# A change to a kernel

A Trainium2 kernel in raw Bass. Each change is traced through the code before it is run; then its result is given, and at the end why.

## The inputs

From the reference program:

~~~python
kernel_name = 'mk_decoder_preln_d1_seqx_r4_251c52'
~~~

The reference program's inputs, by name, type and shape:

~~~text
x: float32 [4, 1024, 256]
ctx_1024: float32 [4, 77, 256]
L0_attn_qkv_w: float32 [768, 256]
L0_attn_qkv_b: float32 [768]
L0_attn_proj_w: float32 [256, 256]
L0_attn_proj_b: float32 [256]
L0_xattn_Wk: float32 [256, 256]
L0_xattn_Wv: float32 [256, 256]
L0_xattn_bv: float32 [256]
L0_xattn_Wq: float32 [256, 256]
L0_xattn_bq: float32 [256]
L0_xattn_Wo: float32 [256, 256]
L0_xattn_bo: float32 [256]
L0_ffn_norm_weight: float32 [256]
L0_ffn_router_w: float32 [8, 256]
L0_ffn_router_b: float32 [8]
L0_ffn_fc1_w: float32 [8, 1024, 256]
L0_ffn_fc1_b: float32 [8, 1024]
L0_ffn_fc2_w: float32 [8, 256, 1024]
L0_ffn_fc2_b: float32 [8, 256]
~~~

## The kernel

This version passes the check below. Parts that the changes do not touch are left out, as marked.

~~~python
import numpy as np
from contextlib import ExitStack
import concourse.bass as bass
from concourse import mybir
from concourse.alu_op_type import AluOpType as ALU
ACT = mybir.ActivationFunctionType
AX = mybir.AxisListType
F32 = mybir.dt.float32
BF16 = mybir.dt.bfloat16
I32 = mybir.dt.int32
F32R = mybir.dt.float32r
P = 128
B, L, C = 4, 1024, 256
T = B * L
H, D = 16, 16
SK = 77
E, FF = 8, 1024
CAP = T // E
KC = C // P
CH = 512
NT = CH // P
G = 4
NG = H // G
KT = L // P
# ... lines 25 to 28 left out
VW = 32
EPS = 1e-5
MAGIC = float(0x5F3759DF)
CW = ("wp", "wk", "wv", "wq", "wo", "wr", "bp", "bo", "nw", "br", "bv", "bq")
class Chain:
    def __init__(self, eng, sem, base):
        self.eng, self.sem, self.base, self.n = eng, sem, base, 0
    def __call__(self, ins):
        ins.then_inc(self.sem, 1)
        self.n += 1
        self.eng.wait_ge(self.sem, self.base + self.n)
def turns(eng, turn, n):
    turn(0)
    with eng.Fori(1, n) as i:
# ... lines 43 to 50 left out
def rsqrt(v, step, y, x, t):
    guess(v, step, y, x, t)
    for _ in range(3):
        newton(v, step, y, x, t)
def statistics(v, step, x, st, mv, ve, scale=1.0, eps=EPS):
    for t in range(NT):
        ins = v.bn_stats(st[:, t, :], x[:, t, :])
        if t == NT - 1:
            step(ins)
    v.memset(ve, 0.0)
    for t in range(NT):
        ins = v.bn_aggr(mv[:, t, :], st[:, t, :])
# ... lines 63 to 69 stand in the diff
        sem = lambda n: ctx.enter_context(nc.semaphore(n))
# ... lines 71 to 103 stand in the diff
        s_pa = sem("a_leading_part")
        s_pb = sem("a_trailing_part")
        s_v0 = sem("a_v_filled")
        s_dch = sem("a_dve_step")
        s_pch = sem("a_pool_step")
        block = ctx.enter_context(nc.Block())
        def after(eng, s, n):
            if n > 0:
                eng.wait_ge(s, n)
        def store_v(sp, c):
            i, h = c // 2, c % 2
            sp.dma_start(vst[i][:, NT * h:NT * h + NT, :],
                         vsb[:, h].rearrange("p t h d -> p t (h d)")).then_inc(s_vs[h], 16)
        def store_qk(sp, c):
            i, h = c // 2, c % 2
            half = slice(CH * h, CH * h + CH)
            for f in range(4):
                for m in (1, 0):
                    dst = (qst, kst)[f // 2][i][8 * (f % 2):8 * (f % 2) + 8, 16 * m:16 * m + 16, half]
                    sp.dma_start(dst, parts[:, f, m, half].bitcast(F32)).then_inc(s_qs[h], 16)
        def last_stores(sp):
# ... lines 125 to 142 stand in the diff
                if c == J - 4:
                    for h in range(2):
                        sp.wait_ge(s_vs[h], 16)
                        sp.wait_ge(s_qs[h], 128)
                    sp.wait_ge(s_clear0, 4)
                if J - 4 <= c < J - 1:
                    load_group(sp, *group0, qst, kst, vst, 0, 0, part=c - J + 4)
        @block.scalar
# ... lines 151 to 168 stand in the diff
                    after(act, s_qs[c % 2], 128 * (c // 2))
                act.wait_ge(s_rt, n + 1)
                at = slice(CH * (c % 2) + P * t, CH * (c % 2) + P * t + P)
                nc.scalar.activation(parts[:, :, 0, at], ps[:, 6 + n % 2, :].rearrange("p (f n) -> p f n", f=4),
# ... lines 173 to 194 stand in the diff
        def _(dve):
            v = nc.vector
# ... lines 197 to 229 stand in the diff
                dve.wait_ge(s_pa, n + 1)
# ... lines 231 to 255 stand in the diff
            for n, a in enumerate(group0[:2]):
# ... lines 257 to 266 stand in the diff
                    ss = sn[:, n % KT, u::2].unsqueeze(1).to_broadcast([P, 2 * H, D // 2])
# ... lines 268 to 273 stand in the diff
        def _(pe):
            mm = nc.tensor.matmul
# ... lines 276 to 281 stand in the diff
                                  is_transpose=True, start=True, stop=True)
# ... lines 283 to 295 stand in the diff
                pe.wait_ge(s_rot, n + 1)
                after(pe, s_pb, n - 1)
                for f in range(4):
                    last = mm(ps[:, 6 + q, P * f:P * f + P], rot[:, c % 2, t, P * f:P * f + P], ident[:],
                              is_transpose=True, start=True, stop=True)
# ... lines 301 to 307 stand in the diff
                    project(NT * c + t)
                    if NT * c + t >= LAG:
                        rotated(NT * c + t - LAG)
                    if t == 1 and c + 1 < J:
# ... lines 312 to 317 stand in the diff
    for r in range(2):
        g.memset(a[HR * r + RZ:HR * r + HR, :, :].bitcast(F32), 0.0).then_inc(s, 1)
        pool.wait_ge(s, n + r + 1)
def load_group(sp, q, k, v, s_ld, qst, kst, vst, b, g, part=None):
    for s in range(2):
        if part not in (None, s):
            continue
        heads = slice(G * g + s, G * g + G, 2)
        for dst, src, runs in ((q, qst, ((0, 0, 16), (16, 0, 32))), (k, kst, ((0, 0, 32), (32, 0, 16)))):
            for to, lo, n in runs:
                sp.dma_start(dst[HR * s + to:HR * s + to + n, :, :].bitcast(F32),
                             src[b][heads][:, lo:lo + n, :].rearrange("h r n -> r h n")).then_inc(s_ld, 16)
    if part in (None, 2):
# ... lines 331 to 340 stand in the diff
    for n in ("b1", "b2", "w1", "w2"):
        if wait:
            wait(n)
        if n == "w1":
            sp.dma_start(ew[n][:], wts[n][e].rearrange("(k p) f -> p k f", p=P)).then_inc(s_ew[n], 16)
        elif n == "w2":
            sp.dma_start(ew[n][:], wts[n][e].rearrange("(f p) c -> p f c", p=P)).then_inc(s_ew[n], 16)
        elif n == "b1":
            sp.dma_start(ew[n][:, x], wts[n][e]).then_inc(s_ew[n][x], 16)
        else:
            sp.dma_start(ew[n][:, x], wts[n][e].partition_broadcast(P)).then_inc(s_ew[n][x], 16)
class Tail:
    def __init__(self, sb, sem, ost, dsum):
        self.ost, self.dsum = ost, dsum
        self.osb, self.rb, self.att = [sb(n, [P, 2, CH]) for n in ("b_out", "b_rec_spread", "b_att")]
        self.sT, self.rT = [sb(n, [P, 2, D]) for n in ("b_sums", "b_rec")]
# ... lines 357 to 359 left out
    def sums(self, sp, n, x):
        sp.wait_ge(self.s_oe, n + 1)
        for j in range(G):
            sp.dma_start(self.sT[VW * j:VW * j + VW, x, :], self.osb[VW * j + D:VW * j + D + 1, x, :])\
# ... lines 364 to 367 left out
    def spread(self, sp, n, x):
        sp.wait_ge(self.s_rec, n + 1)
        sp.dma_start(self.dsum[x].rearrange("j (p c) -> (j p) c", c=D), self.rT[:, x, :]).then_inc(self.s_ro, 16)
        sp.wait_ge(self.s_ro, 16 * n + 16)
        for j in range(G):
            sp.dma_start(self.rb[VW * j:VW * j + D, x, :], self.dsum[x][j:j + 1, :].to_broadcast([D, CH]))\
                .then_inc(self.s_rb, 16)
    def scale(self, pool, g, n, x, done):
# ... lines 376 to 385 left out
def attend(nc, ps, ident, group0, s_clear0, stores, last_stores, tail, cw, s_cw, wts, qst, kst, vst):
    ctx = ExitStack()
    with ctx:
        sb = lambda n, s, d=F32: ctx.enter_context(nc.sbuf_tensor(n, s, d))
        sem = lambda n: ctx.enter_context(nc.semaphore(n))
        two = lambda n: [sem(f"{n}0"), sem(f"{n}1")]
# ... lines 392 to 403 left out
        s_clear = [s_clear0] + [sem(f"b_pad_cleared{g}") for g in range(1, NG)]
        s_one = [sem(f"b_minus_rows_in{g}") for g in range(NG)]
        s_zero = sem("b_max_cleared")
        s_ld = [group0[3]] + [sem(f"b_loaded{g}") for g in range(1, NG)]
# ... lines 408 to 461 left out
        def _(sp):
            def rows(g, h):
# ... lines 464 to 469 left out
            def ones(g):
                sp.wait_ge(s_clear[g], 4)
                for s in range(2):
                    sp.dma_start(ks[g][HR * s + RS:HR * s + HR, :, :].bitcast(F32)
                                 .rearrange("r p (h c) -> r (p h) c", c=CH),
                                 minus[:].unsqueeze(1).to_broadcast([2, 2 * L // CH, CH])).then_inc(s_one[g], 16)
# ... lines 476 to 482 left out
            def body(i, first, last):
                n = before(i, first)
                for hg in range(NH):
# ... lines 486 to 493 left out
                    if not (last and hg == NH - 1):
                        sp.wait_ge(s_ra, n["rows"] + hg + 1)
# ... lines 496 to 505 left out
        def _(act):
            def take(m, x):
                act.wait_ge(s_pv, KT * (m + 1))
                if not (isinstance(m, int) and m < 2):
                    act.wait_ge(s_att, m - 1)
                nc.scalar.activation(osb[:, x, :], ps[:, PV, :], ACT.Copy).then_inc(s_oe, 1)
            def body(i, first, last):
                for hg in range(NH):
                    for kt in range(KT):
# ... lines 515 to 517 left out
                        for u in range(2):
# ... lines 519 to 521 left out
                            nc.scalar.activation(pr[:, S % NP, u], ps[:, 2 * u:2 * u + 2, :], ACT.Exp,
                                                 scale=D ** -0.5).then_inc(s_ex[u], 1)
# ... lines 524 to 526 left out
        def _(pool):
            g_ = nc.gpsimd
            def load(b, g):
                load_group(pool, qs[g], ks[g], vs[g], s_ld[g] if g else s_again, qst, kst, vst, b, g)
            g_.memset(minus[:], -1.0).then_inc(s_minus, 1)
            pool.wait_ge(s_minus, 1)
            for h in range(2):
                pool.wait_ge(stores[2][h], 16 * (B - 1))
                pool.wait_ge(stores[3][h], 128 * (B - 1))
# ... lines 536 to 566 left out
        def _(dve):
# ... lines 568 to 577 left out
            def rows(n, m, last):
# ... lines 579 to 582 left out
                v.tensor_tensor(mT[:, 1, :], rows_, mT[:, 0, :].bitcast(F32), ALU.subtract).then_inc(s_ra, 1)
# ... lines 584 to 609 left out
        def _(pe):
            def free(n, items, m):
                if m >= NR:
# ... lines 613 to 615 left out
                    else:
                        pe.wait_ge(s_ra, n["rows"] + count(lead, "rows"))
                elif "items" in n:
                    pe.wait_ge(s_mr, n["max"])
                    pe.wait_ge(s_ra, n["rows"])
            def maxima(k, n, items, m, last):
# ... lines 622 to 627 left out
                nc.tensor.matmul(ps[:, bank(last), :], qs[g][stack, p, at:at + P],
                                 ks[g][stack, p, CH * kh:CH * kh + CH], start=True, stop=True).then_inc(s_mm, 1)
            def rows(hg, n, items, m, last):
# ... lines 631 to 702 left out
def cross_attend(nc, ps, ident, tail, cw, s_w, ew, s_ew, sums, s_sum, lg, x, ost, wts, out, xrow):
    ctx = ExitStack()
    with ctx:
        sb = lambda n, s, d=F32: ctx.enter_context(nc.sbuf_tensor(n, s, d))
        sem = lambda n: ctx.enter_context(nc.semaphore(n))
        two = lambda n: [sem(f"{n}0"), sem(f"{n}1")]
        wp, wk, wv, wq, wo, wr, bp, bo, nw, br, bv, bq = [cw[n] for n in CW]
        J = 2 * B
        NS = J + 2
# ... lines 712 to 715 left out
        ones = sb("c_ones", [P, P])
# ... lines 717 to 730 left out
        xn = sb("c_xn", [P, 2, NT, C])
        z = sb("c_z", [P, 2, NT, C])
        attT = sb("c_attT", [P, 2, KC, CH])
        xnT = sb("c_xnT", [P, KC, CH])
        pT = sb("c_probsT", [SK, CH])
        st = sb("c_st", [P, 2 * NT, 6])
        mv = sb("c_mv", [P, NS, 2 * NT, 2])
        ve, rs, nm = [sb(f"c_{n}", [P, NS, 2 * NT]) for n in ("ve", "rs", "nm")]
        tm = sb("c_tm", [P, 2 * NT])
# ... lines 740 to 777 left out
        def after(eng, s, n):
            if n > 0:
                eng.wait_ge(s, n)
        @block.sync
        def _(sp):
            def load(j):
                b, q = j // 2, j % 2
                after(sp, s_m1, 2 * j - 2)
                if j == J - 2:
                    for h in range(2):
                        sp.wait_ge(tail.s_os[h], 16 * G * B * NG)
                sp.dma_start(attT[:, q], ost[b][q].rearrange("k p n -> p k n")).then_inc(s_at[q], 16)
                after(sp, s_xb, j - 1)
                sp.dma_start(xs[:, q], x[b, q].rearrange("t p c -> p t c")).then_inc(s_xi[q], 16)
            sp.dma_start(cT[:], wts["ctxT"]).then_inc(s_cx, 16)
            load(0)
            load(1)
            tail.sums(sp, LAST, 1)
            tail.spread(sp, LAST, 1)
            load_expert(sp, ew, s_ew, wts, 0, 0)
            for n in range(2):
                sp.dma_start(sums[n][:], wts[("blk", "low")[n]]).then_inc(s_sum, 16)
            tail.store(sp, LAST, B - 1, NG - 1, 1)
            for s in range(NS + 1):
                if s + 2 < J:
                    load(s + 2)
# ... lines 804 to 814 left out
        @block.scalar
        def _(act):
            copy = lambda o, a, **k: nc.scalar.activation(o, a, ACT.Copy, **k)
            def normalise(o, a, n, m, s):
                for t in range(NT):
                    u = NT * m + t
# ... lines 821 to 827 stand in the diff
            for e in range(KC):
                act.wait_ge(s_vp, e + 1)
                nc.scalar.activation(vp[:, e, :], ps[:, 2 + e, 0:ALLK], ACT.Identity, bias=bv[:, e:e + 1])\
                    .then_inc(s_vpe, 1)
            for k in range(KC):
                act.wait_ge(s_kq, k + 1)
                copy(kqw[:, :, k, 0:SK], ps[:, 6 + k, 0:ALLK].rearrange("p (b n) -> p b n", b=B), scale=C ** -0.5)\
# ... lines 835 to 837 left out
            copy(cb[:, :, 0:SK], ps[:, 0, 0:ALLK].rearrange("p (b n) -> p b n", b=B), scale=C ** -0.5)
            copy(csum[:], ps[:, 0, ALLK:ALLK + E]).then_inc(s_kqe, 1)
            def fold_values():
                for c in range(KC):
                    act.wait_ge(s_vt, c + 1)
                    nc.scalar.activation(voT[:, c, :], ps[:, 2 + c, 0:ALLK], ACT.Identity, bias=bo[:, c:c + 1])\
                        .then_inc(s_vte, 1)
                for g in range(2):
                    act.wait_ge(s_vo, g + 1)
                    copy(vo[:, 2 * g:2 * g + 2, :], ps[0:SK, (3, 7)[g], :].rearrange("p (b c) -> p b c", c=C))\
                        .then_inc(s_voe, 1)
                act.wait_ge(s_vo, 3)
                copy(vw[:], ps[0:SK, 2, 0:B * E].rearrange("p (b e) -> p b e", e=E)).then_inc(s_voe, 1)
            for s in range(NS + 1):
                if 0 <= s - 2 < J:
                    act.wait_ge(s_tp, s - 1)
                    copy(pT[:], ps[0:SK, 2, :]).then_inc(s_tpe, 1)
                if 0 <= s - 1 < J:
                    j = s - 1
                    act.wait_ge(s_st, s)
                    normalise(xn[:, j % 2], x1[:, j % 3], j, 0, s_na)
                if 0 <= s - 1 < J:
                    act.wait_ge(s_tn, s)
                    for k in range(KC):
                        last = copy(xnT[:, k, :], ps[:, k, :])
# ... lines 863 to 865 left out
                if 0 <= s - 3:
                    j = s - 3
                    act.wait_ge(s_st, s)
                    after(act, s_sr[j % 2], 16 * (j // 2))
                    normalise(z[:, j % 2], x2[:, j % 2], j + 2, 1, s_nb)
                if 0 <= s - 1 < J:
                    j = s - 1
                    act.wait_ge(s_mx, s)
                    for t in range(NT):
                        last = nc.scalar.activation(pe_[:, j % 2, t, :], sc[:, j, t, 0:SK], ACT.Exp,
                                                    bias=mx[:, j % 2, t:t + 1])
                    last.then_inc(s_ex, 1)
        @block.gpsimd
# ... lines 879 to 885 stand in the diff
                g.tensor_tensor(xb[:, j % 2], xs[:, j % 2], bp[:].unsqueeze(1).to_broadcast([P, NT, C]), ALU.add)\
                    .then_inc(s_xb, 1)
            bias(0)
            bias(1)
            tail.scale(pool, g, LAST, 1, NG * B)
            for j in range(2, J):
                bias(j)
        @block.vector
        def _(dve):
            v = nc.vector
            chain = Chain(dve, s_ch, 0)
# ... lines 897 to 903 stand in the diff
            v.tensor_copy(kqw[:, :, :, SK:SW], wrn[:].unsqueeze(1).to_broadcast([P, B, KC, E])).then_inc(s_set, 1)
            dve.wait_ge(s_one, 1)
            for k in range(KC):
                ins = v.tensor_scalar(bqb[:, k, :], ones[:], bq[:, k:k + 1], None, ALU.mult)
            ins.then_inc(s_set, 1)
            dve.wait_ge(s_set, 4)
# ... lines 910 to 916 left out
            def moments(m, a):
                for t in range(NT):
                    ins = v.bn_stats(st[:, NT * m + t, :], a[:, t, :])
                return ins
            def probabilities(j):
                x = j % 2
                dve.wait_ge(s_ex, j + 1)
                chain(v.tensor_reduce(sm[:, x], pe_[:, x], AX.X, ALU.add))
                chain(v.reciprocal(rc[:, x], sm[:, x]))
                v.tensor_tensor(pn[:, x], pe_[:, x], rc[:, x].unsqueeze(2).to_broadcast([P, NT, SK]),
                                ALU.mult).then_inc(s_pn, 1)
            for s in range(NS):
                first, second = s < J, 0 <= s - 2
                if first:
                    dve.wait_ge(s_xb, s + 1)
                    residual(s_m1, s_m1e, s, (4, 5), xb[:, s % 2], x1[:, s % 3])
                    ins = moments(0, x1[:, s % 3])
                if second:
                    j = s - 2
                    after(dve, s_so[j % 2], 16 * (j // 2))
                    after(dve, s_nb, j - 1)
                    residual(s_m2, s_m2e, j, (3, 7), x1[:, j % 3], x2[:, j % 2])
                    ins = moments(1, x2[:, j % 2])
                chain(ins)
                u = slice(0 if first else NT, 2 * NT if second else NT)
                for t in range(u.start, u.stop):
                    ins = v.bn_aggr(mv[:, s, t, :], st[:, t, :])
                chain(ins)
# ... lines 945 to 953 left out
                if 0 <= s - 1 < J:
# ... lines 955 to 958 left out
                    v.tensor_tensor(sc[:, j, :, 0:w], ps[:, 6, 0:NT * SZ].rearrange("p (t n) -> p t n", t=NT)[:, :, 0:w],
                                    cb[:, j // 2, 0:w].unsqueeze(1).to_broadcast([P, NT, w]), ALU.add).then_inc(s_sce, 1)
                    dve.wait_ge(s_sce, s)
                    v.tensor_reduce(mx[:, j % 2], sc[:, j, :, 0:SK], AX.X, ALU.max, negate=True).then_inc(s_mx, 1)
                newton(v, chain, *root)
                if 0 <= s - 1 < J:
                    probabilities(s - 1)
                newton(v, chain, *root)
                v.scalar_tensor_tensor(nm[:, s, u], mv[:, s, u, 0], -1.0, rs[:, s, u], ALU.mult, ALU.mult)\
                    .then_inc(s_st, 1)
            dve.wait_ge(s_sc, J + 1)
            ones_, twos = slice(0, NT), slice(NT, 2 * NT)
            v.tensor_copy(sc[:, J, :, SW:SZ], ps[:, 6, 0:NT * SZ].rearrange("p (t n) -> p t n", t=NT)[:, :, SW:SZ])
            v.tensor_tensor(ru[:], ve[:, 0:J, ones_], rs[:, 0:J, ones_], ALU.mult)
            chain(v.tensor_tensor(dm[:], mv[:, 0:J, ones_, 0], mv[:, 2:NS, twos, 0], ALU.subtract))
            over = lambda a: a.unsqueeze(3).to_broadcast([P, J, NT, E])
            v.tensor_tensor(lb[:], over(dm[:]), csum[:].unsqueeze(1).unsqueeze(1).to_broadcast([P, J, NT, E]), ALU.mult)
            chain(v.tensor_tensor(la[:], sc[:, 0:J, :, SK:SW], over(ru[:]), ALU.mult))
            chain(v.tensor_tensor(lb[:], lb[:], sc[:, 1:J + 1, :, SW:SZ], ALU.add))
            chain(v.tensor_tensor(la[:], la[:], lb[:], ALU.add))
            chain(v.tensor_tensor(la[:], la[:], over(rs[:, 2:NS, twos]), ALU.mult))
            v.tensor_tensor(lg[:].rearrange("p (j t) e -> p j t e", t=NT), la[:],
                            br[:].unsqueeze(1).unsqueeze(1).to_broadcast([P, J, NT, E]), ALU.add)
        @block.tensor
        def _(pe):
            mm = nc.tensor.matmul
            def product(o, ops):
                for m, (a, b) in enumerate(ops):
                    last = mm(o, a, b, start=(m == 0), stop=(m == len(ops) - 1))
                return last
            def project(j):
                q = j % 2
                pe.wait_ge(s_at[q], 16 * (j // 2) + 16)
                for t in range(NT):
                    if t % 2 == 0:
                        after(pe, s_m1e, 2 * j - 1 + t // 2)
                    last = product(ps[:, 4 + t // 2, C * (t % 2):C * (t % 2) + C],
# ... lines 996 to 1002 stand in the diff
            project(0)
            for e in range(KC):
                product(ps[:, 2 + e, 0:ALLK], [(wv[:, k, P * e:P * e + P], cT[:, k, :]) for k in range(KC)])\
                    .then_inc(s_vp, 1)
            pe.wait_ge(s_kpe, KC)
            for c in range(KC):
                product(ps[:, 6 + c, 0:ALLK], [(wq[:, k, P * c:P * c + P], kp[:, k, :]) for k in range(KC)])\
# ... lines 1010 to 1012 left out
            product(ps[:, 0, ALLK:ALLK + E], [(ones[:], wrn[:, k, :]) for k in range(KC)]).then_inc(s_kq, 1)
            def fold_values():
                pe.wait_ge(s_vpe, KC)
                for c in range(KC):
                    product(ps[:, 2 + c, 0:ALLK], [(wo[:, k, P * c:P * c + P], vp[:, k, :]) for k in range(KC)])\
                        .then_inc(s_vt, 1)
                pe.wait_ge(s_vte, KC)
                for b in range(B):
                    for c in range(KC):
                        last = mm(ps[0:SK, (3, 7)[b // 2], C * (b % 2) + P * c:C * (b % 2) + P * c + P],
                                  voT[:, c, SK * b:SK * b + SK], ident[:], is_transpose=True, start=True, stop=True)
# ... lines 1024 to 1029 left out
            for s in range(NS):
                if 0 <= s - 2 < J:
                    pe.wait_ge(s_pn, s - 1)
                    after(pe, s_tpe, s - 2)
                    for t in range(NT):
                        last = mm(ps[0:SK, 2, P * t:P * t + P], pn[:, s % 2, t, :], ident[:],
# ... lines 1036 to 1038 left out
                if 0 <= s - 2 < J:
                    j = s - 2
                    pe.wait_ge(s_tpe, s - 1)
                    for t in range(NT):
                        if t % 2 == 0:
                            after(pe, s_m2e, 2 * j - 1 + t // 2)
# ... lines 1045 to 1079 left out
def experts(nc, ps, ident, ew, s_w, sums, s_in, lg, nw, xrow, wts, out):
    ctx = ExitStack()
    with ctx:
        sb = lambda n, s, d=F32: ctx.enter_context(nc.sbuf_tensor(n, s, d))
        sem = lambda n: ctx.enter_context(nc.semaphore(n))
        two = lambda n: [sem(f"{n}0"), sem(f"{n}1")]
        NTT = T // P
# ... lines 1087 to 1134 left out
        wr = sb("d_wr", [P, E * NTT])
# ... lines 1136 to 1147 left out
        xh, xl = [sb(f"e_xT{n}", [P, KC, CAP], F32R) for n in ("h", "l")]
# ... lines 1149 to 1180 left out
        s_xh = sem("e_xT_leading_ready")
# ... lines 1182 to 1198 left out
        def _(sp):
            def turn(i):
                for x in range(2):
# ... lines 1202 to 1208 left out
                    load_expert(sp, ew, s_w, wts, n + 1, 1 - x, lambda kind: waits[kind]())
# ... lines 1210 to 1214 left out
        def _(act):
# ... lines 1216 to 1219 left out
            def split_w1(n):
                act.wait_ge(s_w["w1"], 16 * n + 16)
# ... lines 1222 to 1226 left out
            def split_w2(n, x, last):
                act.wait_ge(s_w["w2"], 16 * n + 16)
                if not (isinstance(n, int) and n < 2):
                    act.wait_ge(s_f2, 2 * n - 2)
                nc.scalar.activation(w2h[:, x], w2[:], ACT.Copy).then_inc(s_w2h, 1)
            def rows(n):
# ... lines 1233 to 1235 left out
                last.then_inc(s_xh, 1)
# ... lines 1237 to 1239 left out
            def body(i, last):
                for x in range(2):
                    n = 2 * i + x
                    act.wait_ge(s_w["b1"][x], 16 * i + 16)
                    if not (isinstance(n, int) and n == 0):
                        act.wait_ge(s_f2, 2 * n)
                    for f in range(FT):
# ... lines 1247 to 1250 left out
                        nc.scalar.activation(hf[:, f % NH, :], ps[:, UP[f % len(UP)], :], ACT.Gelu,
                                             bias=b1[:, x, f:f + 1]).then_inc(s_h, 1)
# ... lines 1253 to 1294 left out
        def _(dve):
# ... lines 1296 to 1308 left out
            v.tensor_tensor(z[:], lg[:], mx[:].unsqueeze(2).to_broadcast([P, NTT, E]), ALU.subtract).then_inc(s_z, 1)
# ... lines 1310 to 1435 left out
            def rows(n):
                dve.wait_ge(s_xh, n + 1)
# ... lines 1438 to 1450 left out
            def body(i, last):
                for x in range(2):
# ... lines 1453 to 1457 left out
                    for f in range(FT):
                        dve.wait_ge(s_h, FT * n + f + 1)
                        v.tensor_tensor(hl[:, f, :], hf[:, f % NH, :], hh[:, f, :], ALU.subtract).then_inc(s_hl, 1)
                        if start and f == 0:
                            dve.wait_ge(s_w2h, 1)
                            v.tensor_tensor(w2l[:, 0], w2[:], w2h[:, 0], ALU.subtract).then_inc(s_w2l, 1)
# ... lines 1464 to 1483 left out
                    dve.wait_ge(s_w["b2"][x], 16 * i + 16)
                    for h in range(2):
                        dve.wait_ge(s_f2, 2 * n + h + 1)
                        dve.wait_ge(s_y, CT * n)
                        v.tensor_tensor(yb[:, 2 * h:2 * h + 2, :],
                                        ps[:, 5 + h, :].rearrange("p (t c) -> p t c", c=C),
                                        b2[:, x, :].unsqueeze(1).to_broadcast([P, 2, C]), ALU.add).then_inc(s_yb, 1)
                        if more and h == 0:
                            dve.wait_ge(s_w2h, n + 2)
                            v.tensor_tensor(w2l[:, 1 - x], w2[:], w2h[:, 1 - x], ALU.subtract).then_inc(s_w2l, 1)
# ... lines 1494 to 1496 left out
        def _(pe):
            mm = nc.tensor.matmul
# ... lines 1499 to 1505 left out
            for k in range(BITS // 2):
                pe.wait_ge(s_cnt, k + 1)
                mm(ps[:, 1, 0:3], blkb[:], cnt[:], start=True, stop=True).then_inc(s_tot, 1)
            pe.wait_ge(s_tie, 1)
            mm(ps[:, 1, 4:5], blkb[:], above[:], start=True, stop=True)
            mm(ps[:, 1, 6:7], lowb[:], run[:, 2 * P - 1:2 * P], start=True, stop=True).then_inc(s_tit, 1)
            pe.wait_ge(s_sel, 1)
            mm(ps[:, 1, 8:9], lowb[:], run[:, 2 * P - 1:2 * P], start=True, stop=True).then_inc(s_set, 1)
# ... lines 1514 to 1534 left out
            def rows(i, x):
# ... lines 1536 to 1550 left out
            def body(i, last):
                for x in range(2):
# ... lines 1553 to 1556 left out
                    for f in range(FT):
# ... lines 1558 to 1560 left out
                        product(ps[:, UP[f % len(UP)], :], [(a[:, k, units], b[:, k, :]) for k in range(KC)
                                                      for a, b in ((w1h, xh), (w1h, xl), (w1l, xh))]).then_inc(s_f1, 1)
# ... lines 1563 to 1575 left out
                    for h in range(2):
                        if not (isinstance(n, int) and n == 0):
                            pe.wait_ge(s_yb, 2 * n + h - 1)
                        for t in range(2):
                            if h == 1 and t == 1 and more:
                                if x == 0:
                                    rows(i, 1)
                                else:
                                    rows(i + 1, 0)
                            tokens = slice(P * (2 * h + t), P * (2 * h + t) + P)
# ... lines 1586 to 1593 left out
_INS = ["x", "ctx_1024", "L0_attn_qkv_w", "L0_attn_qkv_b", "L0_attn_proj_w", "L0_attn_proj_b", "L0_xattn_Wk",
# ... lines 1595 to 1597 left out
def program(nc, a, out):
    scratch = lambda n, s, d=F32: nc.dram_tensor(n, s, d).ap()
    qst = scratch("q_stacks", (B, H, 32, L))
    kst = scratch("k_stacks", (B, H, 32, L))
    vst = scratch("v_tiles", (B, P, KT, H * VW))
    ost = scratch("attended", (B, 2, KC, P, CH))
    dsum = scratch("reciprocals", (2, G, CH))
    xrow = scratch("rows", (B, 2, NT, P, C))
    tiles = "(b h t p) c -> b h t p c"
    x5 = a["x"].rearrange(tiles, b=B, h=2, t=NT)
    out5 = out.rearrange(tiles, b=B, h=2, t=NT)
    shapes = {"wr": [P, KC, E], "br": [P, E], "bv": [P, KC], "bq": [P, KC], "bo": [P, KC], "nw": [P, KC], "bp": [P, C]}
    shapes.update({n: [P, KC, C] for n in ("wp", "wk", "wv", "wq", "wo")})
    with ExitStack() as ctx:
        hold = lambda n, s, d=F32, c=ctx: c.enter_context(nc.sbuf_tensor(n, s, d))
        signal = lambda n: ctx.enter_context(nc.semaphore(n))
        ps = ctx.enter_context(nc.psum_tensor("banks", [P, 8, 512], F32))
        ident = hold("ident", [P, P])
        cw = {n: hold(f"c_{n}", shapes[n]) for n in CW}
        s_id, s_ld0, s_cw, s_sum = [signal(n) for n in ("ident_in", "group0_loaded", "c_weights_in", "sums_in")]
        s_ew = {n: signal(f"e_{n}_in") for n in ("w1", "w2")}
        s_ew.update({n: [signal(f"e_{n}_in{x}") for x in range(2)] for n in ("b1", "b2")})
        tail = Tail(hold, signal, ost, dsum)
        with ExitStack() as early:
            group0 = (hold("b_q0", [P, 2, L], F32R, early), hold("b_k0", [P, 2, L], F32R, early),
                      hold("b_v0", [P, KT, G, VW], F32, early), s_ld0)
# ... lines 1624 to 1631 stand in the diff
        ew = {"w1": hold("e_w1", [P, KC, FF]), "w2": hold("e_w2", [P, FF // P, C]),
              "b1": hold("e_b1", [P, 2, FF // P]), "b2": hold("e_b2", [P, 2, C])}
        cross_attend(nc, ps, ident, tail, cw, s_cw, ew, s_ew, sums, s_sum, lg, x5, ost, a, out5, xrow)
        experts(nc, ps, ident, ew, s_ew, sums, s_sum, lg, cw["nw"], xrow.rearrange("b h t p c -> (b h t p) c"), a, out)
def kernel(**inputs):
    import concourse.bacc as bacc
    from concourse.bass_utils import run_bass_kernel_spmd
    v = {n: np.asarray(inputs[n]) for n in _INS}
    pieces = lambda m: m.reshape(KC, P, m.shape[-1]).transpose(1, 0, 2)
    inv = (np.float32(1.0) / np.float32(10000.0) ** (np.arange(0, D, 2, dtype=np.float32) / np.float32(D))).astype(np.float32)
    ang = np.arange(L, dtype=np.float32)[:, None] * inv[None, :]
    ang = np.concatenate([ang, ang], axis=-1)
    sign = np.where(np.arange(D) % 2 == 0, -1.0, 1.0)
    table = lambda m: m.astype(np.float32).reshape(KT, P, D).transpose(1, 0, 2)
    e16 = np.arange(P) // 16
# ... lines 1647 to 1653 stand in the diff
        "low": (same & (np.arange(P)[:, None] < np.arange(P)[None, :])).astype(np.float32),
        "ctxT": v["ctx_1024"].transpose(2, 0, 1).reshape(KC, P, B * SK).transpose(1, 0, 2),
        "wp": v["L0_attn_proj_w"].T, "bp": v["L0_attn_proj_b"],
        "wk": v["L0_xattn_Wk"].T, "wv": v["L0_xattn_Wv"].T, "wq": v["L0_xattn_Wq"], "wo": v["L0_xattn_Wo"].T,
        "bv": v["L0_xattn_bv"].reshape(KC, P).T, "bq": v["L0_xattn_bq"].reshape(KC, P).T, "bo": v["L0_xattn_bo"].reshape(KC, P).T,
        "nw": v["L0_ffn_norm_weight"].reshape(KC, P).T, "wr": v["L0_ffn_router_w"].T, "br": v["L0_ffn_router_b"],
        "w1": v["L0_ffn_fc1_w"].transpose(0, 2, 1), "w2": v["L0_ffn_fc2_w"].transpose(0, 2, 1),
        "b1": v["L0_ffn_fc1_b"].reshape(E, FF // P, P).transpose(0, 2, 1), "b2": v["L0_ffn_fc2_b"],
# ... lines 1662 to 1668 left out
    out = nc.dram_tensor("out_x", (T, C), F32, kind="ExternalOutput").ap()
    program(nc, a, out)
    r = run_bass_kernel_spmd(nc, [feeds], core_ids=[0])
    return r.results[0]["out_x"].reshape(B, L, C)
~~~

## The check

Each version is built for the chip and then run in the instruction-level simulator with its race detector on. The run must end, and the outputs must be finite and agree with the reference within bounds. A version can fail by a data race, a semaphore race, a deadlock, NaN or inf, wrong values, a read of memory that it has not written, or a refusal by the build. The simulator fills memory that was never written with NaN and refuses most reads of bytes that still belong to an earlier tile.

## Change 1, to the kernel above

~~~diff
--- before.py
+++ after.py
@@ -63,7 +63,7 @@
         if t == NT - 1:
             step(ins)
     step(v.tensor_scalar(ve, mv[:, :, 1], scale, eps, ALU.mult, ALU.add))
-def project_qkv(nc, ps, ident, s_id, group0, s_clear0, stores, x, wqkv, bqkv, cos, sin, ident_in, qst, kst, vst):
+def project_qkv(nc, ps, ident, s_id, group0, s_clear0, stores, cw, x, wts, qst, kst, vst):
     ctx = ExitStack()
     with ctx:
         sb = lambda n, s, d=F32: ctx.enter_context(nc.sbuf_tensor(n, s, d))
@@ -71,33 +71,44 @@
         two = lambda n: [sem(f"{n}0"), sem(f"{n}1")]
         J = 2 * B
         LAG = 3
+        NX = 4
         w = sb("a_w", [P, KC, 3 * C])
-        bias = sb("a_bias", [P, 3 * C])
+        wh, wl = [sb(f"a_w_{n}", [P, KC, 3 * C], F32R) for n in ("leading", "trailing")]
+        bias = sb("a_bias", [2, 2 * C])
+        bh = sb("a_bias_leading", [2, 2 * C], F32R)
+        rows = sb("a_bias_rows", [2, 2 * C], F32R)
+        sign = sb("a_bias_sign", [2, 1])
+        ones = sb("a_ones", [P, P], F32R)
+        bv = sb("a_bias_v", [P, KC])
+        bvb = sb("a_bias_v_spread", [P, KC, P])
         cs = sb("a_cos", [P, KT, D])
         sn = sb("a_sin", [P, KT, D])
-        xin = sb("a_x", [P, 2, NT, C])
+        xin = sb("a_x", [P, NX, NT, C])
         st = sb("a_st", [P, 2, NT, 6])
-        mv = sb("a_mv", [P, 2, NT, 2])
-        ve = sb("a_ve", [P, 2, NT])
-        rs = sb("a_rs", [P, 2, NT])
-        tm = sb("a_tm", [P, 2, NT])
-        nm = sb("a_nm", [P, 2, NT])
+        mv = sb("a_mv", [P, NX, NT, 2])
+        ve, rs, tm, nm = [sb(f"a_{n}", [P, NX, NT]) for n in ("ve", "rs", "tm", "nm")]
         xn = sb("a_xn", [P, 2, NT, C])
-        xnT = sb("a_xnT", [P, 2, KC, CH])
+        xh, xl = [sb(f"a_xnT_{n}", [P, 2, KC, CH], F32R) for n in ("leading", "trailing")]
         qk = sb("a_qk", [P, 2, 2 * C])
         t1 = sb("a_t1", [P, 2, 2 * C])
         t2 = sb("a_t2", [P, 2, 2 * C])
         rot = sb("a_rot", [P, 2, NT, 2 * C])
         parts, vsb, s_vs, s_qs = stores
         s_w = sem("a_weights_in")
-        s_x = two("a_x_in")
+        s_tab = sem("a_tables_in")
+        s_wp = sem("a_next_weights_in")
+        s_x = [sem(f"a_x_in{n}") for n in range(NX)]
+        s_wh, s_wl = sem("a_weights_leading"), sem("a_weights_trailing")
+        s_bias = sem("a_bias_step")
+        s_bp = sem("a_bias_v_product")
         s_stat = sem("a_stats_ready")
         s_xn = sem("a_xn_ready")
         s_xT = sem("a_xn_transposed")
+        s_xh = sem("a_xnT_leading_ready")
         s_xe = sem("a_xnT_ready")
         s_qk = sem("a_qkv_product")
-        s_qke = sem("a_qkv_taken")
-        s_qb = sem("a_qk_biased")
+        s_qc = sem("a_qk_copied")
+        s_vc = sem("a_v_copied")
         s_t1 = sem("a_cos_part")
         s_rot = sem("a_rotated")
         s_rt = sem("a_rot_transposed")
@@ -125,18 +136,23 @@
             store_v(sp, J - 1)
             store_qk(sp, J - 1)
         def load(eng, c):
-            eng.dma_start(xin[:, c % 2], x[c // 2, c % 2].rearrange("t p c -> p t c")).then_inc(s_x[c % 2], 16)
+            eng.dma_start(xin[:, c % NX], x[c // 2, c % 2].rearrange("t p c -> p t c")).then_inc(s_x[c % NX], 16)
         @block.sync
         def _(sp):
             load(sp, 0)
-            sp.dma_start(ident[:], ident_in).then_inc(s_id, 16)
+            sp.dma_start(w[:], wts["wqkv"]).then_inc(s_w, 16)
+            sp.dma_start(ident[:], wts["ident"]).then_inc(s_id, 16)
             load(sp, 1)
-            sp.dma_start(w[:], wqkv).then_inc(s_w, 16)
-            sp.dma_start(bias[:], bqkv.partition_broadcast(P)).then_inc(s_w, 16)
-            sp.dma_start(cs[:], cos).then_inc(s_w, 16)
-            sp.dma_start(sn[:], sin).then_inc(s_w, 16)
+            sp.dma_start(bias[:], wts["bqkv"][0:2 * C].partition_broadcast(2)).then_inc(s_tab, 16)
+            sp.dma_start(cs[:], wts["cos"]).then_inc(s_tab, 16)
+            sp.dma_start(sn[:], wts["sin"]).then_inc(s_tab, 16)
+            load(sp, 2)
+            load(sp, 3)
+            sp.dma_start(cw["wp"][:], wts["wp"].rearrange("(k p) n -> p k n", p=P)).then_inc(s_wp, 16)
+            sp.dma_start(cw["bp"][:], wts["bp"].partition_broadcast(P)).then_inc(s_wp, 16)
+            sp.dma_start(bv[:], wts["bvqkv"]).then_inc(s_wp, 16)
             for c in range(1, J):
-                sp.wait_ge(s_qke, NT * c)
+                sp.wait_ge(s_vc, NT * c)
                 store_v(sp, c - 1)
                 sp.wait_ge(s_pb, NT * c)
                 store_qk(sp, c - 1)
@@ -151,18 +167,28 @@
         def _(act):
             def normalise(c):
                 h = c % 2
-                act.wait_ge(s_stat, c + 1)
+                act.wait_ge(s_stat, c + 1 if c < 2 else 2 + c // 2)
                 after(act, s_xT, c - 1)
                 for t in range(NT):
-                    last = nc.scalar.activation(xn[:, h, t, :], xin[:, h, t, :], ACT.Identity,
-                                                bias=nm[:, h, t:t + 1], scale=rs[:, h, t:t + 1])
+                    last = nc.scalar.activation(xn[:, h, t, :], xin[:, c % NX, t, :], ACT.Identity,
+                                                bias=nm[:, c % NX, t:t + 1], scale=rs[:, c % NX, t:t + 1])
                 last.then_inc(s_xn, 1)
             def take(c):
                 act.wait_ge(s_xT, c + 1)
                 after(act, s_qk, NT * c - NT)
                 for k in range(KC):
-                    last = nc.scalar.activation(xnT[:, c % 2, k, :], ps[:, k, :], ACT.Copy)
-                last.then_inc(s_xe, 1)
+                    last = nc.scalar.activation(xh[:, c % 2, k, :], ps[:, k, :], ACT.Copy)
+                last.then_inc(s_xh, 1)
+            def copy(n):
+                c, t, q = n // NT, n % NT, n % 2
+                act.wait_ge(s_qk, n + 1)
+                after(act, s_rot, n - 1)
+                nc.scalar.activation(qk[:, q, :], ps[:, 2 + q, :], ACT.Copy).then_inc(s_qc, 1)
+                if t == 0:
+                    act.wait_ge(s_v0, 2)
+                    after(act, s_vs[c % 2], 16 * (c // 2))
+                nc.scalar.activation(vsb[:, c % 2, t, :, 0:D], ps[:, 4 + q, 0:C].rearrange("p (h d) -> p h d", d=D),
+                                     ACT.Copy).then_inc(s_vc, 1)
             def split(n):
                 c, t = n // NT, n % NT
                 if t == 0:
@@ -173,22 +199,25 @@
                                      ACT.Copy).then_inc(s_pa, 1)
             def refill(c):
                 if c < J:
-                    act.wait_ge(s_xn, c - 1)
+                    act.wait_ge(s_xn, c - NX + 1)
                     load(act, c)
+            act.wait_ge(s_w, 16)
+            nc.scalar.activation(wh[:], w[:], ACT.Copy).then_inc(s_wh, 1)
             normalise(0)
-            refill(2)
+            refill(NX)
             take(0)
             normalise(1)
-            refill(3)
+            refill(NX + 1)
             for c in range(J):
                 for t in range(NT):
+                    copy(NT * c + t)
                     if NT * c + t >= LAG:
                         split(NT * c + t - LAG)
                     if t == 1 and c + 1 < J:
                         take(c + 1)
                 if c + 2 < J:
                     normalise(c + 2)
-                    refill(c + 4)
+                    refill(c + 2 + NX)
             for n in range(NT * J - LAG, NT * J):
                 split(n)
         @block.vector
@@ -197,33 +226,31 @@
             chain = Chain(dve, s_dch, 0)
             def moments(c):
                 h = c % 2
-                dve.wait_ge(s_x[h], 16 * (c // 2) + 16)
-                after(dve, s_xn, c - 1)
+                dve.wait_ge(s_x[c % NX], 16 * (c // NX) + 16)
                 for t in range(NT):
-                    ins = v.bn_stats(st[:, h, t, :], xin[:, h, t, :])
+                    ins = v.bn_stats(st[:, h, t, :], xin[:, c % NX, t, :])
                 chain(ins)
                 for t in range(NT):
-                    ins = v.bn_aggr(mv[:, h, t, :], st[:, h, t, :])
+                    ins = v.bn_aggr(mv[:, c % NX, t, :], st[:, h, t, :])
                 chain(ins)
-            def spread(c):
-                h = c % 2
-                chain(v.tensor_scalar(ve[:, h], mv[:, h, :, 1], 1.0, EPS, ALU.mult, ALU.add))
-                rsqrt(v, chain, rs[:, h], ve[:, h], tm[:, h])
-                v.scalar_tensor_tensor(nm[:, h], mv[:, h, :, 0], -1.0, rs[:, h], ALU.mult, ALU.mult).then_inc(s_stat, 1)
+            def spread(c, n):
+                u = slice(c % NX, c % NX + n)
+                after(dve, s_xn, c - NX + n)
+                chain(v.tensor_scalar(ve[:, u], mv[:, u, :, 1], 1.0, EPS, ALU.mult, ALU.add))
+                rsqrt(v, chain, rs[:, u], ve[:, u], tm[:, u])
+                v.scalar_tensor_tensor(nm[:, u], mv[:, u, :, 0], -1.0, rs[:, u], ALU.mult, ALU.mult).then_inc(s_stat, 1)
+            def trailing(c):
+                dve.wait_ge(s_xh, c + 1)
+                for k in range(KC):
+                    last = v.tensor_tensor(xl[:, c % 2, k, :], ps[:, k, :], xh[:, c % 2, k, :].bitcast(F32), ALU.subtract)
+                last.then_inc(s_xe, 1)
             def rotate(n):
                 c, t, q = n // NT, n % NT, n % 2
-                h = c % 2
                 dve.wait_ge(s_qk, n + 1)
                 after(dve, s_rot, n - 1)
-                if t == 0:
-                    after(dve, s_vs[h], 16 * (c // 2))
-                v.tensor_tensor(qk[:, q, :], ps[:, 2 + q, :], bias[:, 0:2 * C], ALU.add).then_inc(s_qb, 1)
-                v.tensor_tensor(vsb[:, h, t, :, 0:D], ps[:, 4 + q, 0:C].rearrange("p (h d) -> p h d", d=D),
-                                bias[:, 2 * C:3 * C].rearrange("p (h d) -> p h d", d=D), ALU.add).then_inc(s_qke, 1)
-                dve.wait_ge(s_qb, n + 1)
                 v.tensor_tensor(t1[:, q, :].rearrange("p (h d) -> p h d", d=D),
-                                qk[:, q, :].rearrange("p (h d) -> p h d", d=D),
-                                cs[:, 4 * h + t, :].unsqueeze(1).to_broadcast([P, 2 * H, D]), ALU.mult)\
+                                ps[:, 2 + q, :].rearrange("p (h d) -> p h d", d=D),
+                                cs[:, n % KT, :].unsqueeze(1).to_broadcast([P, 2 * H, D]), ALU.mult)\
                     .then_inc(s_t1, 1)
             def split(n):
                 c, t = n // NT, n % NT
@@ -231,25 +258,42 @@
                 at = slice(CH * (c % 2) + P * t, CH * (c % 2) + P * t + P)
                 v.tensor_tensor(parts[:, :, 1, at], ps[:, 6 + n % 2, :].rearrange("p (f n) -> p f n", f=4),
                                 parts[:, :, 0, at], ALU.subtract).then_inc(s_pb, 1)
-            for c in range(2):
-                moments(c)
-                spread(c)
+            moments(0)
+            spread(0, 1)
+            moments(1)
+            spread(1, 1)
+            v.memset(ones[:].bitcast(F32), 1.0)
+            v.memset(sign[:], -1.0).then_inc(s_bias, 1)
+            dve.wait_ge(s_bias, 1)
+            v.memset(sign[0:1], 0.0)
+            dve.wait_ge(s_tab, 48)
+            v.tensor_copy(bh[:], bias[:]).then_inc(s_bias, 1)
+            dve.wait_ge(s_bias, 2)
+            v.scalar_tensor_tensor(rows[:], bh[:].bitcast(F32), sign[:, 0:1], bias[:], ALU.mult, ALU.add).then_inc(s_bias, 1)
+            trailing(0)
             v.memset(vsb[:], 0.0).then_inc(s_v0, 1)
             dve.wait_ge(s_v0, 1)
             v.memset(vsb[:, :, :, :, D:D + 1], 1.0).then_inc(s_v0, 1)
-            dve.wait_ge(s_v0, 2)
-            dve.wait_ge(s_w, 64)
             for c in range(J):
                 for t in range(NT):
                     rotate(NT * c + t)
                     if NT * c + t >= LAG:
                         split(NT * c + t - LAG)
-                    if t == 1 and c + 2 < J:
-                        moments(c + 2)
-                    if t == 2 and c + 2 < J:
-                        spread(c + 2)
+                    if t == 2 and c + 1 < J:
+                        trailing(c + 1)
+                    if c % 2 == 0 and c + 2 < J:
+                        if t in (0, 1):
+                            moments(c + 2 + t)
+                        if t == 1:
+                            spread(c + 2, 2)
+            dve.wait_ge(s_wp, 48)
+            for k in range(KC):
+                last = v.tensor_scalar(bvb[:, k, :], ones[:].bitcast(F32), bv[:, k:k + 1], None, ALU.mult)
+            last.then_inc(s_bias, 1)
             for n in range(NT * J - LAG, NT * J):
                 split(n)
+            dve.wait_ge(s_bp, 1)
+            v.tensor_tensor(cw["bp"][:], ps[:, 2, 0:C], cw["bp"][:], ALU.add)
         @block.gpsimd
         def _(pool):
             g = nc.gpsimd
@@ -257,10 +301,14 @@
                 if n:
                     pool.wait_ge(s_stat, 2)
                 clear_pad(g, pool, a, s_clear0, 2 * n)
-            pool.wait_ge(s_w, 64)
+                if n == 0:
+                    pool.wait_ge(s_wh, 1)
+                    g.tensor_tensor(wl[:], w[:], wh[:].bitcast(F32), ALU.subtract).then_inc(s_wl, 1)
+                    pool.wait_ge(s_wl, 1)
+            pool.wait_ge(s_tab, 48)
             for n in range(NT * J):
                 c, t, q = n // NT, n % NT, n % 2
-                pool.wait_ge(s_t1, n + 1)
+                pool.wait_ge(s_qc, n + 1)
                 src = qk[:, q, :].rearrange("p (h j u) -> p h j u", j=D // 2, u=2)
                 dst = t2[:, q, :].rearrange("p (h j u) -> p h j u", j=D // 2, u=2)
                 for u in range(2):
@@ -268,6 +316,7 @@
                     ins = g.tensor_tensor(dst[:, :, :, u], src[:, :, :, 1 - u], ss, ALU.mult)
                 ins.then_inc(s_pch, 1)
                 pool.wait_ge(s_pch, n + 1)
+                pool.wait_ge(s_t1, n + 1)
                 after(pool, s_rt, n - 2 * NT + 1)
                 g.tensor_tensor(rot[:, c % 2, t, :], t1[:, q, :], t2[:, q, :], ALU.add).then_inc(s_rot, 1)
         @block.tensor
@@ -276,6 +325,7 @@
             def transposes(c):
                 pe.wait_ge(s_xn, c + 1)
                 after(pe, s_xe, c)
+                after(pe, s_xh, c)
                 for k in range(KC):
                     for t in range(NT):
                         last = mm(ps[:, k, P * t:P * t + P], xn[:, c % 2, t, P * k:P * k + P], ident[:],
@@ -283,13 +333,15 @@
                 last.then_inc(s_xT, 1)
             def project(n):
                 c, t, q = n // NT, n % NT, n % 2
-                after(pe, s_qke, n - 1)
-                for k in range(KC):
-                    mm(ps[:, 2 + q, :], xnT[:, c % 2, k, P * t:P * t + P], w[:, k, 0:2 * C],
-                       start=(k == 0), stop=(k == KC - 1))
-                for k in range(KC):
-                    last = mm(ps[:, 4 + q, 0:C], xnT[:, c % 2, k, P * t:P * t + P], w[:, k, 2 * C:3 * C],
-                              start=(k == 0), stop=(k == KC - 1))
+                after(pe, s_vc, n - 1)
+                after(pe, s_t1, n - 1)
+                h, l = [a[:, c % 2, :, P * t:P * t + P] for a in (xh, xl)]
+                products = [(a[:, k, :], m, k) for k in range(KC) for a, m in ((h, wh), (h, wl), (l, wh))]
+                mm(ps[:, 2 + q, :], ones[0:2, :], rows[:], start=True, stop=False)
+                for m, (a, b, k) in enumerate(products):
+                    mm(ps[:, 2 + q, :], a, b[:, k, 0:2 * C], start=False, stop=(m == len(products) - 1))
+                for m, (a, b, k) in enumerate(products):
+                    last = mm(ps[:, 4 + q, 0:C], a, b[:, k, 2 * C:3 * C], start=(m == 0), stop=(m == len(products) - 1))
                 last.then_inc(s_qk, 1)
             def rotated(n):
                 c, t, q = n // NT, n % NT, n % 2
@@ -301,7 +353,9 @@
                 last.then_inc(s_rt, 1)
             pe.wait_ge(s_id, 16)
             transposes(0)
-            pe.wait_ge(s_w, 64)
+            pe.wait_ge(s_wl, 1)
+            pe.wait_ge(s_wh, 1)
+            pe.wait_ge(s_bias, 3)
             for c in range(J):
                 pe.wait_ge(s_xe, c + 1)
                 for t in range(NT):
@@ -312,6 +366,12 @@
                         transposes(c + 1)
             for n in range(NT * J - LAG, NT * J):
                 rotated(n)
+            pe.wait_ge(s_bias, 4)
+            pe.wait_ge(s_t1, NT * J)
+            pe.wait_ge(s_qc, NT * J)
+            for k in range(KC):
+                last = mm(ps[:, 2, 0:C], bvb[:, k, :], cw["wp"][:, k, :], start=(k == 0), stop=(k == KC - 1))
+            last.then_inc(s_bp, 1)
     return last_stores
 LD = 9 * 16
 def clear_pad(g, pool, a, s, n):
@@ -331,10 +391,9 @@
         sp.dma_start(v[:].rearrange("p t h d -> p t (h d)"),
                      vst[b][:, :, G * VW * g:G * VW * g + G * VW]).then_inc(s_ld, 16)
 def load_context_weights(sp, cw, s_cw, wts):
-    for n in ("wp", "wk", "wv", "wq", "wo", "wr"):
+    for n in ("wk", "wv", "wq", "wo", "wr"):
         sp.dma_start(cw[n][:], wts[n].rearrange("(k p) n -> p k n", p=P)).then_inc(s_cw, 16)
-    for n in ("bp", "br"):
-        sp.dma_start(cw[n][:], wts[n].partition_broadcast(P)).then_inc(s_cw, 16)
+    sp.dma_start(cw["br"][:], wts["br"].partition_broadcast(P)).then_inc(s_cw, 16)
     for n in ("bv", "bq", "bo", "nw"):
         sp.dma_start(cw[n][:], wts[n]).then_inc(s_cw, 16)
 def load_expert(sp, ew, s_ew, wts, e, x, wait=None):
@@ -821,7 +880,7 @@
                     last = nc.scalar.activation(o[:, t, :], a[:, t, :], ACT.Identity,
                                                 bias=nm[:, n, u:u + 1], scale=rs[:, n, u:u + 1])
                 last.then_inc(s, 1)
-            act.wait_ge(s_w, 12 * 16)
+            act.wait_ge(s_w, 10 * 16)
             for e in range(KC):
                 act.wait_ge(s_kp, e + 1)
                 copy(kp[:, e, :], ps[:, e, 0:ALLK]).then_inc(s_kpe, 1)
@@ -879,7 +938,7 @@
         def _(pool):
             g = nc.gpsimd
             g.memset(ones[:], 1.0).then_inc(s_one, 1)
-            pool.wait_ge(s_w, 12 * 16)
+            pool.wait_ge(s_w, 10 * 16)
             def bias(j):
                 pool.wait_ge(s_xi[j % 2], 16 * (j // 2) + 16)
                 after(pool, s_m1e, 2 * j - 2)
@@ -897,7 +956,7 @@
             v.memset(cb[:], 0.0).then_inc(s_set, 1)
             v.memset(eps[:, 0], EPS)
             v.memset(eps[:, 1], EPS * EPS).then_inc(s_set, 1)
-            dve.wait_ge(s_w, 12 * 16)
+            dve.wait_ge(s_w, 10 * 16)
             for k in range(KC):
                 ins = v.tensor_scalar(wrn[:, k, :], wr[:, k, :], nw[:, k:k + 1], None, ALU.mult)
             chain(ins)
@@ -996,7 +1055,7 @@
                                    [(attT[:, q, k, P * t:P * t + P], wp[:, k, :]) for k in range(KC)])
                     if t % 2:
                         last.then_inc(s_m1, 1)
-            pe.wait_ge(s_w, 12 * 16)
+            pe.wait_ge(s_w, 10 * 16)
             pe.wait_ge(s_cx, 16)
             for e in range(KC):
                 product(ps[:, e, 0:ALLK], [(wk[:, k, P * e:P * e + P], cT[:, k, :]) for k in range(KC)]).then_inc(s_kp, 1)
@@ -1624,8 +1683,7 @@
             s_clear0 = signal("group0_pad_cleared")
             stores = (hold("a_parts", [P, 4, 2, L], F32R, early), hold("a_v", [P, 2, NT, H, VW], F32, early),
                       [signal(f"a_v_stored{h}") for h in range(2)], [signal(f"a_qk_stored{h}") for h in range(2)])
-            last_stores = project_qkv(nc, ps, ident, s_id, group0, s_clear0, stores, x5, a["wqkv"], a["bqkv"], a["cos"], a["sin"], a["ident"],
-                        qst, kst, vst)
+            last_stores = project_qkv(nc, ps, ident, s_id, group0, s_clear0, stores, cw, x5, a, qst, kst, vst)
             attend(nc, ps, ident, group0, s_clear0, stores, last_stores, tail, cw, s_cw, a, qst, kst, vst)
         lg = hold("logits", [P, T // P, E])
         sums = [hold(n, [P, P]) for n in ("same_expert", "same_expert_before")]
@@ -1647,7 +1705,7 @@
     same = e16[:, None] == e16[None, :]
     arrays = {
         "x": v["x"].reshape(T, C),
-        "wqkv": pieces(v["L0_attn_qkv_w"].T), "bqkv": v["L0_attn_qkv_b"],
+        "wqkv": pieces(v["L0_attn_qkv_w"].T), "bqkv": v["L0_attn_qkv_b"], "bvqkv": v["L0_attn_qkv_b"][2 * C:].reshape(KC, P).T,
         "cos": table(np.cos(ang.astype(np.float64))), "sin": table(np.sin(ang.astype(np.float64)) * sign),
         "ident": np.eye(P, dtype=np.float32),
         "blk": same.astype(np.float32),
~~~

### Trace

1. Hunks in order.
- Signature takes `cw`, `wts`.
- Buffers: `wh`, `wl`, `bh`, `rows`, `sign`, `ones`, `bv`, `bvb`, `xh`, `xl`; `xin`, `mv`, `ve`, `rs`, `tm` and `nm` get 4 slots; new semaphores `s_tab`, `s_wp`, `s_wh`, `s_wl`, `s_bias`, `s_bp`, `s_xh`, `s_qc`, `s_vc`.
- Sync: loads regrouped; `wp`, `bp`, `bv` on `s_wp`; `store_v` waits on `s_vc`.
- ScalarE: `normalise` counts, `take` writes `xh`, new `copy` reads banks 2+q and 4+q.
- ScalarE loop: `wh` copy, `refill` offsets.
- VectorE: `spread(c, n)`, `trailing` (banks 0, 1), `rotate` reads bank 2+q.
- VectorE body: bias rows, `bvb`, final add into `cw["bp"]`.
- GpSimd, two hunks: `wl`, waits on `s_qc`, then `s_t1`.
- TensorE, four hunks: `s_xh` wait, split products with a bias matmul, start waits, `bvb` product in bank 2.
- `load_context_weights` shrinks; four waits go from 12·16 to 10·16.
- Call site and `bvqkv`.

2. DMA counts. `s_w` has one DMA and a wait for 16. `s_tab` has three and waits for 48; `s_wp` has three and a wait for 48. `s_cw` has 5 + 1 + 4 = 10 DMAs, matching `10 * 16`. Every wait is for the full count.

3. `xin` slots. Chunks 0 to 3 come from sync. `refill(4)` waits `s_xn >= 1`, so `normalise(0)` has read slot 0; `moments(0)` precedes it through `s_stat`. `refill(7)` waits `s_xn >= 4` for slot 3. `moments(4)` waits `s_x[0] >= 32`, `moments(7)` waits `s_x[3] >= 32`. One load per slot is in flight.

4. `s_stat`. The increments are `spread(0,1)` 1, `(1,1)` 2, `(2,2)` 3, `(4,2)` 4, `(6,2)` 5. `normalise` waits 1, 2, 3, 3, 4, 4, 5, 5, which agrees. Can `spread(4,2)` overwrite slots 0:2 of `rs` and `nm` early? `after(dve, s_xn, c - NX + n)` gives 2, and 4 for c = 6, which covers both earlier readers.

5. Banks 0 and 1. `take(c)` waits `s_xT >= c+1`, and `trailing(c)` waits `s_xh >= c+1`, so ScalarE's reads end before VectorE's begin. `transposes(c)` waits `s_xe >= c`. `take(2)` waits `s_qk >= 4` before it overwrites `xh[:, 0]`, and `xl[:, 0]` follows through `s_xh`. `project` sits behind `s_xe >= c+1`, which carries both parts.

6. Bias rows. `memset(sign[0:1], 0.0)` follows the wait `s_bias >= 1` and has no increment of its own; the `bh` copy stands between it and the reader, and the reader waits `s_bias >= 2`. The Trainium skill, VectorE: DVE Perf Modes, states that an intervening op or a semaphore removes the stale same-engine read. Row 0 is `bh·0 + bias` rounded, row 1 is `bias − bh`; against `ones[0:2, :]` they sum to the bias. TensorE waits `s_bias >= 3`, which also follows the `ones` memset. All operands start at partition 0.

7. Bank 2+q, writer against readers. `project(n)` waits `s_vc >= n-1` and `s_t1 >= n-1`. For n = 2, `copy(0)` and `rotate(0)` are finished before bank 2 is rewritten; `s_vc` comes from the second activation, behind the `qk` copy on the same queue. The group has `start=True` once, on the bias matmul over all 512 columns, and six products add to it.

8. Bank 2+q, reader against reader. ScalarE: `act.wait_ge(s_qk, n + 1)`, `after(act, s_rot, n - 1)`, then `activation(qk[:, q, :], ps[:, 2 + q, :], ACT.Copy)`. VectorE: `dve.wait_ge(s_qk, n + 1)`, `after(dve, s_rot, n - 1)`, then `tensor_tensor(t1..., ps[:, 2 + q, :]..., ALU.mult)`. Does any other wait order the two?
- n = 0: none of VectorE's earlier waits, `s_xh >= 1`, `s_tab`, `s_bias` and `s_v0` among them, needs `copy(0)`. ScalarE waits on nothing that `rotate(0)` raises. One increment, `s_qk` = 1, releases both onto bank 2, all 128 partitions.
- n = 2: both wait `s_qk >= 3` and `s_rot >= 1`; same bank again.
- n = 31: VectorE's latest ScalarE wait is `s_pa >= 28` from `split(27)`, which ScalarE issues after `copy(30)` and before `copy(31)`. Bank 3 is unordered.
`s_qc` is waited on by GpSimd and TensorE only, and `s_t1` likewise. The old code had VectorE as the only reader of these banks. The Trainium skill, PSUM — Partial Sum Buffer, states that two different engines on one bank and quadrant at once raise `PSUM_COLLISION`, a ScalarE read with a VectorE read included, and that colliding readers mostly get wrong data. The pair is unordered on all 32 trips, first at n = 0: a PSUM bank conflict.

9. SBUF rotation buffers. `qk[:, q]` is rewritten after `s_rot >= n-1`. GpSimd lost the early `s_t1` wait that kept `t2[:, q]` behind the add of n−2; `s_qc >= n+1` now carries `s_rot >= n-1` through `copy`. The add waits `s_t1 >= n+1`. `n % KT` equals `4*h + t`.

10. `vsb`. The removed VectorE waits reappear in `copy` at t = 0: `s_v0 >= 2` and `s_vs[c % 2] >= 16 * (c // 2)`. `store_v(c-1)` waits `s_vc >= 4c`. The head of `last_stores` is left out.

11. Cycles. `project(0)` needs `s_wl` (GpSimd after `s_wh`, which needs only `s_w`), `s_bias >= 3` and `s_xe >= 1`; `trailing(0)` needs `take(0)`, which needs `transposes(0)`. `trailing(1)` at t = 2 needs `take(1)`, issued after `copy(1)`, and `transposes(1)` at TensorE's t = 1, which needs `s_xn >= 2` and `s_xe >= 1`, both earlier. `moments(6)` at c = 4 needs `refill(6)`, issued at the end of ScalarE's c = 0. At the tail, VectorE raises `s_bias` to 4 before `split(29..31)`, and TensorE's `rotated(31)` needs only `s_pb >= 30`. Each wait points backwards.

12. Folded value bias. The final matmul waits `s_bias >= 4` (carrying `s_wp >= 48`), `s_t1 >= 32` and `s_qc >= 32`, so bank 2 is free. It yields Σ `bv[p,k]`·`wp[p,k,n]` on every partition. Softmax rows sum to 1, so adding it to `bp` equals biasing v. The add waits `s_bp >= 1`; `cross_attend` reads `bp` two blocks later.

13. Space per partition. Held tensors come to about 92 KiB (group0 20, parts 32, `vsb` 16, `cw` 11, tail 12). This phase comes to about 95 KiB (weights 18, bias 6, `xin` 16, `xn` 8, `xh`/`xl` 16, `qk`/`t1`/`t2` 12, `rot` 16, small 3). The sum of 187 KiB is under roughly 208.

14. Operand legality. GpSimd's `wl` op touches SBUF only. Each VectorE op has at most one PSUM input. On a GpSimd write to F32R, or an F32R matmul with two contraction rows, the Trainium skill does not say; a refusal there stays possible but unshown.

15. Weighing. Counts, cycles, values and space close. The fault of step 8 lies in the printed waits and holds on every schedule as a missing order, from the first token tile. A build refusal from step 14 would come earlier but is only possible. The remaining doubt is whether the detector reports a read against a read. The version is expected to fail by a PSUM bank conflict between `copy(0)` and `rotate(0)` on bank 2.

Verdict before the run: it fails with a data race (chance of passing: 24 in 100).

### Result

The version failed with a data race.

~~~text
PsumBankConflict: PSUM bank conflict (core 0): Activation READ(banks) and the earlier DVE READ(banks) both use PSUM bank 2, partitions 0-31, and nothing orders them: the earlier instruction is DVE instruction #52 and engine Activation is only synchronized with DVE instructions through #49.
Prior Instruction I-542 : DVE TensorTensor wait:S[a_qkv_product]>=1 out=[dt.float32@a_t1_set:[[1024, 128], [1, 512]]] in=[dt.float32@banks_set+1024:[[4096, 128], [1, 512]], dt.float32@a_cos_set:[[128, 128], [0, 32], [1, 16]]] op=AluOpType.mult  update:S[a_cos_part]++1
Current Instruction I-177 : ACT Activation wait:S[a_qkv_product]>=1 out=[dt.float32@a_qk_set:[[1024, 128], [1, 512]]] in=[dt.float32@banks_set+1024:[[4096, 128], [1, 512]], 0, 1, 0] func=ActivationFunctionType.Copy  update:S[a_qk_copied]++1
~~~

## Trying a fix

Step 8 found this: Activation's I-177 is `copy(0)` and DVE's I-542 is `rotate(0)`, both released by `a_qkv_product` at 1, on bank 2. DVE #52 lies beyond the #49 that Activation knows. `rotate` must wait for `copy`'s `s_qc`, which also covers bank 3.

~~~diff
--- before.py
+++ after.py
@@ -248,4 +248,5 @@
                 c, t, q = n // NT, n % NT, n % 2
                 dve.wait_ge(s_qk, n + 1)
+                dve.wait_ge(s_qc, n + 1)
                 after(dve, s_rot, n - 1)
                 v.tensor_tensor(t1[:, q, :].rearrange("p (h d) -> p h d", d=D),
~~~

`s_qc` reaches n + 1 when the ScalarE read of bank 2+q ends, and `project(n + 2)` still waits for both readers. The new risk is a cycle: `copy(n)` depends on VectorE only through earlier trips, and `s_v0` is waited on after `copy(0)` has raised `s_qc`, so none appears. A value error or a second fault that the conflict hid remains possible but less likely. Chance of passing: 86 in 100.

The patched version passed the check.

The run confirms that ordering `rotate(n)` behind `copy(n)` clears the conflict and that the added wait closes no cycle. It does not test a chip, on which the patched version was not run. The patch cures the fault and keeps the whole change. It gives up only the overlap of the two reads. No other place needs mending: `trailing` already waits for `s_xh`, and VectorE's `split` for `s_pa`.

## Why change 1 failed

The Trainium skill, PSUM — Partial Sum Buffer, gives the rule: two engines must not access one bank and quadrant at once, reads against reads included. Before the change VectorE alone read these banks in this phase, and took the cosine product from `qk` in SBUF. On a chip, overlapping reads would raise the error with status 1004 and mostly return wrong data; the failing version was not run on one.

The trace in hindsight. Step 8 decided it, with the right pair, bank and trip. Its count of 28 at n = 31 holds, since `split(27)` follows `rotate(30)` and precedes `rotate(31)`. Step 10 is false where it says that the head of `last_stores` is left out: its `def` line is printed and the hunk at line 125 goes on with its body, `store_v(sp, J - 1)` and `store_qk(sp, J - 1)`. Step 11's "needs only `s_pb >= 30`" is also inexact, since `rotated(31)` waits `s_rot >= 32` as well; that wait closes no cycle. The first run settles that the detector reports a read against a read. The patched version's pass shows that the build accepts the F32R operands of step 14, and shows no second fault to the checker. Steps 12 and 13 rested partly on left-out lines.

To carry over. When a change moves a PSUM evacuation to another engine, list every engine that reads or writes each bank and check that a wait, direct or through other engines, orders any two accesses by different engines that share a bank and quadrant. A shared wait on the matmul's semaphore releases both readers at once, and two engines reading one bank and quadrant can collide.
